# A change to a kernel

A Trainium2 kernel in raw Bass. Each change is traced through the code before it is run; then its result is given, and at the end why.

## The inputs

From the reference program:

~~~python
kernel_name = 'mk_xattn_ffn_d4_seqx_r8_f13c59'
~~~

The reference program's inputs, by name, type and shape:

~~~text
x: float32 [8, 256, 128]
ctx_1024: float32 [8, 256, 128]
mask_BxS2_ik0: int32 [8, 256]
mask_BxS2_bk0: bool [8, 256]
L0_xattn_W_Q: float32 [16, 128, 8]
L0_xattn_W_K: float32 [16, 128, 8]
L0_xattn_W_V: float32 [16, 128, 8]
L0_xattn_g_w: float32 [128, 128]
L0_xattn_g_b: float32 [128]
L0_xattn_out_w: float32 [128, 128]
L0_xattn_out_b: float32 [128]
L0_ffn_router_w: float32 [8, 128]
L0_ffn_router_b: float32 [8]
L0_ffn_w1: float32 [8, 512, 128]
L0_ffn_b1: float32 [8, 512]
L0_ffn_w2: float32 [8, 128, 512]
L0_ffn_b2: float32 [8, 128]
L1_xattn_w_cq: float32 [128]
L1_xattn_b_cq: float32 []
L1_xattn_w_c: float32 [128]
L1_xattn_b_c: float32 []
L1_xattn_w_q: float32 [128]
L1_xattn_b_q: float32 []
L1_xattn_W_l: float32 [128, 512]
L1_xattn_b_l: float32 [128]
L1_ffn_Wr: float32 [128, 8]
L1_ffn_Wu: float32 [7, 128, 512]
L1_ffn_Wg: float32 [7, 128, 512]
L1_ffn_Wd: float32 [7, 512, 128]
L1_ffn_Wu_s: float32 [128, 512]
L1_ffn_Wg_s: float32 [128, 512]
L1_ffn_Wd_s: float32 [512, 128]
L2_xattn_Wq: float32 [128, 128]
L2_xattn_bq: float32 [128]
L2_xattn_Wk: float32 [128, 128]
L2_xattn_bk: float32 [128]
L2_xattn_Wv: float32 [128, 128]
L2_xattn_bv: float32 [128]
L2_xattn_Wo: float32 [128, 128]
L2_xattn_bo: float32 [128]
L2_ffn_w1: float32 [512, 128]
L2_ffn_conv_w: float32 [512, 1, 3]
L2_ffn_conv_b: float32 [512]
L2_ffn_w2: float32 [128, 512]
L3_xattn_ln_x_w: float32 [128]
L3_xattn_ln_x_b: float32 [128]
L3_xattn_ln_l_w: float32 [128]
L3_xattn_ln_l_b: float32 [128]
L3_xattn_Wq: float32 [128, 512]
L3_xattn_Wkv: float32 [128, 1024]
L3_xattn_q_scale: float32 [64]
L3_xattn_k_scale: float32 [64]
L3_xattn_Wo: float32 [512, 128]
L3_xattn_ln_o_w: float32 [128]
L3_xattn_ln_o_b: float32 [128]
L3_ffn_router_w0: float32 [128, 32]
L3_ffn_wg0: float32 [32, 128, 64]
L3_ffn_wu0: float32 [32, 128, 64]
L3_ffn_wd0: float32 [32, 64, 128]
L3_ffn_router_w1: float32 [128, 32]
L3_ffn_wg1: float32 [32, 128, 64]
L3_ffn_wu1: float32 [32, 128, 64]
L3_ffn_wd1: float32 [32, 64, 128]
~~~

## The kernel

This version passes the check below. Parts that the changes do not touch are left out, as marked.

~~~python
from contextlib import ExitStack
import numpy as np
import concourse.bass as bass
from concourse import mybir
F32, BF16, I32, U32, U8 = mybir.dt.float32, mybir.dt.bfloat16, mybir.dt.int32, mybir.dt.uint32, mybir.dt.uint8
R32 = mybir.dt.float32r
ALU = mybir.AluOpType
ACT = mybir.ActivationFunctionType
AX = mybir.AxisListType
P = 128
B, S, D = 8, 256, 128
TILES = B * S // P
GROUPS = 4
GT = TILES // GROUPS
GN = GT * P
# ... lines 16 to 22 stand in the diff
        self.eng, self.sem, self.n, self.waited, self.told = eng, sem, 0, {}, None
    def wait_ge(self, sem, n):
        if n > self.waited.get(sem.name, 0):
            self.waited[sem.name] = n
            self.eng.wait_ge(sem, n)
    def step(self):
        self.n += 1
        self.told = (self.sem, self.n)
        return self.sem, 1
    def tell(self, sem, n):
        self.told = (sem, n)
        return sem, 1
    def settle(self):
        if self.told:
            self.wait_ge(*self.told)
class Arena:
    def __init__(self, ap, words, split_view):
        self.slab, self.split_view, self.words, self.at = ap, split_view, words, 0
    def cut(self, shape, dt=F32):
# ... lines 42 to 57 left out
        self.index, self.ap, self.clear, self.full, self.read = index, ap, clear, full, read
class Banks:
    def __init__(self, aps, full, read):
        self.aps, self.sems, self.reads = aps, full, read
        self.fulls, self.uses, self.held, self.at, self.by = [0] * 8, [0] * 8, set(), 0, {}
# ... lines 63 to 74 left out
        self.by[key] = b
        return b
    def give(self, b):
        self.held.discard(b.index)
# ... lines 79 to 82 left out
        self.index, self.ap, self.before, self.read = index, ap, before, None
class Buffers:
    def __init__(self, aps):
        self.aps, self.last, self.held, self.at, self.by = aps, [None] * len(aps), set(), 0, {}
    def take(self, *key):
        n = len(self.aps)
        while self.at % n in self.held:
            self.at += 1
        i = self.at % n
        self.at += 1
        self.held.add(i)
        self.by[key] = self.last[i] = Use(i, self.aps[i], self.last[i])
    def give(self, use, read):
        use.read = read
        self.held.discard(use.index)
    def __call__(self, *key):
        return self.by[key]
def build(nc, ins, out):
    ctx = ExitStack()
    with ctx:
        sems = {}
        def sem(name):
            if name not in sems:
                sems[name] = ctx.enter_context(nc.semaphore(name))
            return sems[name]
        def sb(name, shape, dt=F32):
            t = ctx.enter_context(nc.sbuf_tensor(name, shape, dt))
            return t[tuple(slice(None) for _ in shape)]
        T, V, A, G, Y = nc.tensor, nc.vector, nc.scalar, nc.gpsimd, nc.sync
# ... lines 112 to 115 left out
        xn = sb("xn", [P, TILES, D])
        xnT = sb("xnT", [P, TILES * P])
        ctxt = sb("ctxt", [P, TILES, D])
        ctxT = sb("ctxT", [P, TILES * P])
        ident = sb("ident", [P, P])
        identb = sb("identb", [P, P], BF16)
        ones = sb("ones", [P, P])
# ... lines 123 to 129 left out
        banks = Banks([b[:, :] for b in psum], [sem(f"bank_full{i}") for i in range(8)],
                      [sem(f"bank_read{i}") for i in range(8)])
        SIZES = {"A": 12288, "B": 12288, "C": 4384, "D": 3072, "E": 3880, "G": 4072, "W": 2328}
        slab = {}
        for k, n in SIZES.items():
            with nc.sbuf_tensor("split" + k, [P, n], R32) as t:
                split_view = t[:, :]
            slab[k] = Arena(sb("slab" + k, [P, n]), n, split_view)
# ... lines 138 to 145 stand in the diff
        x_v = ins["x"].rearrange("b (u p) d -> p (b u) d", p=P)
        c_v = ins["ctx_1024"].rearrange("b (u p) d -> p (b u) d", p=P)
        out_v = out.rearrange("b (u p) d -> p (b u) d", p=P)
        UNITS = {"L0x": 4, "L0f": 4, "L1x": 8, "L1f": 2, "L2x": 8, "L2f": 8, "L3x": 8, "L3f": 4}
        def loaded(name, n):
            return sem("in_" + name), 16 * n
        def load(name, dst, src):
            Y.dma_start(dst, src).then_inc(sem("in_" + name), 16)
        def done(name, u):
            if name == "L3x":
                return sem("l3x_added"), u + 1
            if name in ROUTED:
                return sem(name + "_added"), u + 1
            return banks(name, u, "last").read
        def x_ready(name, tiles):
# ... lines 161 to 163 left out
            before = LAYERS[k - 1]
            return done(before, (tiles * UNITS[before] - 1) // TILES)
        def tile_cols(t):
            return slice(t * P, (t + 1) * P)
        def pick_row(k):
            return identb[:, k:k + 1].to_broadcast([P, P])
        def rsqrt(n):
            v, i, y, t = rsq_v[:, 0:n], rsq_i[:, 0:n], rsq_y[:, 0:n], rsq_t[:, 0:n]
            dve.settle()
            V.tensor_scalar(i, v.bitcast(I32), 1, None, ALU.logical_shift_right).then_inc(*dve.step())
# ... lines 174 to 198 left out
        def norm_dve(name, u, n):
            ts = slice(u * n, (u + 1) * n)
            dve.wait_ge(*x_ready(name, (u + 1) * n))
            normalise(x[:, ts, :], xn[:, ts, :], n, (sem(name + "_xn"), u + 1))
        def norm_pe(name, u, n):
            b = banks.take(name, u, "xT")
            pe.wait_ge(*b.clear)
            pe.wait_ge(sem(name + "_xn"), u + 1)
            for k in range(n):
                t = T.transpose(b.ap[:, tile_cols(k)], xn[:, u * n + k, :], ident)
            t.then_inc(b.full[0])
        def norm_act(name, u, n):
            b = banks(name, u, "xT")
            act.wait_ge(*b.full)
            A.activation(xnT[:, u * n * P:(u + 1) * n * P], b.ap[:, 0:n * P], ACT.Copy).then_inc(*act.tell(*b.read))
        def add_to_x(name, u, n):
            b = banks(name, u, "last")
            ts = slice(u * n, (u + 1) * n)
            dve.wait_ge(*b.full)
            V.tensor_tensor(x[:, ts, :], b.ap[:, 0:n * P].rearrange("p (t d) -> p t d", t=n), x[:, ts, :],
                            ALU.add).then_inc(*dve.tell(*b.read))
        def nothing(u, yields):
            for _ in range(yields):
                yield
        def retention():
            H, HD = 16, 8
# ... lines 225 to 496 left out
        def router_dve(name, u, E, kind, coef, tmp):
            logits, top, ex, ssum = tmp
            b = banks(name, u, "logits")
            R = len(coef)
# ... lines 501 to 530 left out
        def router_act(name, u, R, tmp):
            for r in range(R):
                act.wait_ge(sem(name + "_below"), u * R + r + 1)
                A.activation(tmp[2], tmp[2], ACT.Exp).then_inc(*act.tell(sem(name + "_exp"), u * R + r + 1))
        def router_scratch(cut, E):
            return cut([P, GT, E]), cut([P, GT, 8]), cut([P, GT, E]), cut([P, GT])
        def split_x(name, u, xs):
            src = xnT[:, u * GN:(u + 1) * GN]
            V.tensor_copy(xs[0], src).then_inc(*dve.step())
            dve.settle()
            V.tensor_tensor(xs[1], src, xs[0].bitcast(F32), ALU.subtract).then_inc(
                *dve.tell(sem(name + "_split"), u + 1))
        def mm_split(b, w_hi, w_lo, xs):
            T.matmul(b.ap, w_hi, xs[0], start=True, stop=False, skip_group_check=True)
            T.matmul(b.ap, w_lo, xs[0], start=False, stop=False, skip_group_check=True)
            T.matmul(b.ap, w_hi, xs[1], start=False, stop=True, skip_group_check=True).then_inc(b.full[0])
        def moe_gelu():
            E, F = 8, 512
            FB = F // P
            BLK = E * FB
# ... lines 551 to 722 left out
            def wide(self, a):
                return a.unsqueeze(2).to_broadcast([P, self.T, self.E])
# ... lines 725 to 821 left out
                pool.wait_ge(sem(self.name + "_cleared"), 32)
# ... lines 823 to 844 left out
        def moe_swiglu():
            E, F, NB = 8, 512, 14
            FB = F // P
            N = "L1f"
            TU = 2 * GT
# ... lines 850 to 868 left out
                def weights(b):
                    n = u * NB + b
                    if n >= 4:
                        sync.wait_ge(*banks(N, (n - 4) // NB, "y", (n - 4) % NB).full)
                    elif n == 0:
                        sync.wait_ge(*done("L0x", 3))
                    Y.dma_start(ring[n % 4].rearrange("p a f -> p (a f)"),
                                ins["e1_w"][bass.ds(experts[b], 1), :, :].rearrange("e p f -> (e p) f")).then_inc(
                        sem(f"l1f_weights{n % 4}"), 16)
# ... lines 878 to 885 left out
                def store(b):
                    n = u * NB + b
                    sync.wait_ge(*banks(N, u, "y", b).read)
                    Y.dma_start(made_rows[u][b * P:(b + 1) * P, :], yb[n % 3]).then_inc(sem(f"l1f_stored{n % 3}"), 16)
# ... lines 890 to 914 left out
                    pe.wait_ge(sem(N + "_xn"), u + 1)
# ... lines 916 to 953 left out
                def turn(b):
                    n = u * NB + b
                    k = banks.take(N, u, "bT", b)
                    pe.wait_ge(*k.clear)
                    pe.wait_ge(sem(f"l1f_rows{b // (NB // 2)}"), 16 * (u + 1))
                    T.transpose(k.ap[:, 0:P], rowsb[:, b, :], ident).then_inc(k.full[0])
# ... lines 960 to 1000 left out
                normalise(x[:, tiles, :], xn[:, tiles, :], TU, (sem(N + "_xn"), u + 1))
# ... lines 1002 to 1051 left out
                        *(dve.tell(sem(N + "_added"), u + 1) if t == TU - 1 else dve.step()))
# ... lines 1053 to 1118 left out
                    pool.wait_ge(sem(N + "_added"), u)
# ... lines 1120 to 1295 left out
            def on_pool(u):
                yield from nothing(u, 8)
            return in_sync, on_pe, on_dve, on_act, on_pool
        def attention16():
            H, HD, C = 16, 8, 4
# ... lines 1301 to 1545 left out
                def evict(c):
                    ob = banks(N, u, "o", c)
                    act.wait_ge(*ob.full)
                    if u and c == 0:
                        act.wait_ge(*banks(N, u - 1, "oT", 1).full)
                    A.activation(OT[:, c, :], ob.ap[:, 0:S], ACT.Copy).then_inc(*act.tell(*ob.read))
# ... lines 1552 to 1591 left out
        def bitnet():
            F = 512
            FB = F // P
# ... lines 1595 to 1771 left out
            def on_act(u):
# ... lines 1773 to 1781 left out
                A.activation(z["xiT"], b.ap[:, 0:UN], ACT.Copy).then_inc(*act.tell(*b.read))
                b = banks(N, u, "dq")
                act.wait_ge(*b.full)
                A.activation(z["dq"], b.ap[:, 0:UN], ACT.Copy).then_inc(*act.tell(*b.read))
                yield
                for k in range(FB):
                    act.wait_ge(*banks(N, u, "h", k).read)
                    act.wait_ge(*win)
# ... lines 1790 to 1792 left out
                    A.activation(sT[:, k, :], sT[:, k, :], ACT.Silu).then_inc(
# ... lines 1794 to 1796 left out
                for t in range(UT):
# ... lines 1798 to 1803 left out
                    elif u:
                        act.wait_ge(*banks(N, u - 1, "last").full)
                    A.activation(hiTs[t], b.ap.bitcast(BF16)[:, 0:F], ACT.Copy).then_inc(*act.tell(*b.read))
                    yield
                yield
# ... lines 1809 to 1831 stand in the diff
            HB = H * HD // P
            N = "L3x"
            slab["B"].at = slab["W"].at = 0
            cut = slab["B"].cut
            W = cut([P, 2048])
# ... lines 1837 to 1841 left out
            win = loaded("att8", 5)
# ... lines 1843 to 1854 left out
            rs = ce([P, 4])
# ... lines 1856 to 1864 left out
            def in_sync():
# ... lines 1866 to 1878 left out
            def on_pe(u):
                z = sets[u % 2]
                K, Q, Vv = z["K"], z["Q"], z["V"]
# ... lines 1882 to 2019 left out
                V.memset(sets[0]["V"], 1.0).then_inc(*dve.tell(sem("l3x_ones"), 1))
# ... lines 2021 to 2088 left out
                    V.memset(sets[1]["V"], 1.0).then_inc(*dve.tell(sem("l3x_ones"), 2))
# ... lines 2090 to 2125 left out
            def on_act(u):
                z = sets[u % 2]
                K, Q = z["K"], z["Q"]
# ... lines 2129 to 2176 left out
                for n in range(H):
                    half = n % 2
                    for e in range(2):
# ... lines 2180 to 2188 left out
                        else:
                            A.activation(p, b.ap, ACT.Exp).then_inc(*act.tell(*b.read))
# ... lines 2191 to 2193 left out
                for i in range(2):
                    b = banks(N, u, "attT", i)
                    act.wait_ge(*b.full)
                    A.activation(atts[i], b.ap, ACT.Copy).then_inc(*act.tell(*b.read))
# ... lines 2198 to 2201 left out
            def on_pool(u):
                yield from nothing(u, 11)
                pool.wait_ge(sem("l3x_roots"), u + 1)
                for n in range(3):
                    pool.wait_ge(*banks(N, u, "kn", n).read)
                    scale(pool, n, pool.tell(sem("l3x_scaled_pool"), 3 * u + n + 1))
                yield
# ... lines 2209 to 2378 stand in the diff
            active, order = [], []
            def vacant(name, slabs):
                return not any(uses[n] & set(slabs) and finished[n] < UNITS[n] for n in LAYERS[:LAYERS.index(name)])
# ... lines 2382 to 2398 left out
            while start() or active:
                active.sort(key=lambda a: LAYERS.index(a[1]))
                for entry in list(active):
                    unit, n, second, _, u = entry
# ... lines 2403 to 2435 left out
        def sync_program():
            load("const", ident, ins["c_ident"])
            made["L0x"][0]()
            for g in range(GROUPS):
                load(f"x{g}", x[:, g * GT:(g + 1) * GT, :], x_v[:, g * GT:(g + 1) * GT, :])
                load(f"ctx{g}", ctxT[:, g * GN:(g + 1) * GN], ins["ctxT"][:, g * GN:(g + 1) * GN])
            load("ctxt", ctxt, c_v)
            load("route", before.bitcast(mybir.dt.uint16), ins["c_before"])
# ... lines 2444 to 2454 stand in the diff
                Y.dma_start(out_v[:, g * GT:(g + 1) * GT, :], x[:, g * GT:(g + 1) * GT, :]).then_inc(sem("stored"), 16)
            sync.wait_ge(sem("stored"), 16 * GROUPS)
        pe.wait_ge(*loaded("const", 1))
        pe.wait_ge(sem("constants"), 2)
        order = tensor_program()
        V.memset(ones, 1.0).then_inc(*dve.tell(sem("constants"), 1))
        dve.wait_ge(*loaded("const", 1))
        V.tensor_copy(identb, ident).then_inc(*dve.step())
        V.memset(onesb, 1.0).then_inc(*dve.tell(sem("constants"), 2))
        G.memset(zeros, 0.0).then_inc(*pool.tell(sem("zeroed"), 1))
# ... lines 2465 to 2468 left out
def constants():
    c = {}
    c["c_ident"] = np.eye(P, dtype=np.float32)
    H, HD = 16, 8
    half = HD // 2
# ... lines 2474 to 2480 left out
    mid = np.arange(S) - S // 2
# ... lines 2482 to 2496 left out
    one = np.uint16(0x3F80)
    c["c_row9"] = (np.arange(P)[None] % 32 == 9) * one
# ... lines 2499 to 2505 stand in the diff
    f = dict(constants())
    f["x"], f["ctx_1024"] = n["x"], n["ctx_1024"]
    f["ctxT"] = n["ctx_1024"].reshape(B * S, D).T
# ... lines 2509 to 2513 left out
    wide = lambda w: np.concatenate([w, np.zeros((w.shape[0], P - w.shape[1]), w.dtype)], axis=1)
# ... lines 2515 to 2527 left out
    in32 = lambda a: np.concatenate([a.reshape(-1, 16, 8), np.zeros((a.size // D, 16, 24), np.float32)],
                                    axis=2).reshape(-1, 4, P)
# ... lines 2530 to 2532 left out
    cols = np.stack([in32(n["L2_xattn_b" + c])[0] for c in "qk"])
# ... lines 2534 to 2538 left out
    f["b_conv"] = np.concatenate([n["L2_ffn_conv_w"].reshape(4, P, 3), n["L2_ffn_conv_b"].reshape(4, P, 1)],
                                 axis=2).transpose(1, 0, 2)
    f["l3_w"] = np.concatenate([n["L3_xattn_Wq"], n["L3_xattn_Wkv"],
                                n["L3_xattn_Wo"].reshape(4, P, D).transpose(1, 0, 2).reshape(P, -1)], axis=1)
    two = lambda v: np.tile(v, 2)
    f["l3_cols"] = np.stack([n["L3_xattn_ln_x_w"], n["L3_xattn_ln_x_b"], n["L3_xattn_ln_l_w"], n["L3_xattn_ln_l_b"],
                             two(n["L3_xattn_q_scale"]), two(n["L3_xattn_k_scale"])], axis=1)
# ... lines 2546 to 2554 stand in the diff
    import concourse.bacc as bacc
    from concourse.bass_utils import run_bass_kernel_spmd
# ... lines 2557 to 2564 left out
~~~

## The check

Each version is built for the chip and then run in the instruction-level simulator with its race detector on. The run must end, and the outputs must be finite and agree with the reference within bounds. A version can fail by a data race, a semaphore race, a deadlock, NaN or inf, wrong values, a read of memory that it has not written, or a refusal by the build. The simulator fills memory that was never written with NaN and refuses most reads of bytes that still belong to an earlier tile.

## Change 1, to the kernel above

~~~diff
--- before.py
+++ after.py
@@ -16,7 +16,7 @@
 EPS = 1e-5
 ROUND = 1.5 * 2.0 ** 23
 NEG = -1e9
-ROUTED = ("L1f",)
+ROUTED = ("L1f", "L3f")
 LAYERS = ("L0x", "L0f", "L1x", "L1f", "L2x", "L2f", "L3x", "L3f")
 class Lane:
     def __init__(self, eng, sem):
@@ -138,8 +138,9 @@
         keep, keep3 = slab["G"].cut, slab["W"].cut
         zeros, onesb, before = keep([P, P]), keep([P, P], BF16), keep([P, P], BF16)
         order8, blocks8 = keep([P, 8]), keep([1, 32])
+        after_route = slab["G"].at
         routed_rows, routed_made = {}, {}
-        for name, blocks, used in (("L1f", 15, 14),):
+        for name, blocks, used in (("L1f", 15, 14), ("L3f", 48, 48)):
             for u in range(2):
                 routed_rows[name, u] = nc.dram_tensor(f"{name}_rows{u}", (blocks * P, D), F32, kind="Internal").ap()
                 routed_made[name, u] = nc.dram_tensor(f"{name}_made{u}", (used * P, D), F32, kind="Internal").ap()
@@ -1809,23 +1810,6 @@
             def on_pool(u):
                 yield from nothing(u, 17)
             return in_sync, on_pe, on_dve, on_act, on_pool
-        def split3(dst, src, tmp, tells):
-            hi, mid, lo = dst
-            a, c = tmp
-            dve.settle()
-            V.tensor_copy(a, src).then_inc(*dve.step())
-            dve.settle()
-            V.tensor_copy(hi, a).then_inc(*dve.step())
-            V.tensor_tensor(c, src, a, ALU.subtract).then_inc(*dve.step())
-            dve.settle()
-            V.tensor_copy(a, c).then_inc(*dve.step())
-            dve.settle()
-            V.tensor_copy(mid, a).then_inc(*dve.step())
-            V.tensor_tensor(c, c, a, ALU.subtract).then_inc(*dve.step())
-            dve.settle()
-            V.tensor_copy(a, c).then_inc(*dve.step())
-            dve.settle()
-            V.tensor_copy(lo, a).then_inc(*dve.tell(*tells))
         def attention8():
             H, HD, M = 8, 64, 2 * S
             KT4 = M // P
@@ -2209,170 +2193,400 @@
                 yield from nothing(u, 22)
             return in_sync, on_pe, on_dve, on_act, on_pool
         def moe_small():
-            E, PAIRS = 32, 32
+            E, K, BR, CHUNK = 32, 2, 64, 4
+            SEG, TWO = 2 * GT, 2 * E
+            MORE = 16
             N = "L3f"
+            ORDER = (0, 1, 8, 2, 3, 9, 4, 5, 10, 6, 7, 11)
+            STEPS_ = len(ORDER)
             slab["A"].at = 0
             cut = slab["A"].cut
-            wg, wu, wd = cut([P, 4096]), cut([P, 4096]), cut([P, PAIRS, D])
-            wr = keep3([P, P])
-            selb = keep3([P, 16, P], BF16)
+            wg, wu, wd = cut([P, 4096]), cut([P, 4096]), cut([P, E, D])
+            wr = keep3([P, TWO])
+            rowsb = [slab["W"].cut([P, CHUNK, P]) for _ in range(3)]
             win = loaded("moe3", 5)
-            slab["G"].at = 0
+            slab["G"].at = after_route
             cut = slab["G"].cut
-            coef = [cut([P, GT, E]) for _ in range(2)]
-            tmp = router_scratch(cut, E)
-            parts = cut([P, GT, 3 * E])
-            tA, tB = cut([P, GT, E], BF16), tmp[2]
-            cTs = [[cut([3 * E, GN], BF16) for _ in range(2)] for _ in range(2)]
-            hs = [cut([P, GN]) for _ in range(3)]
-            xs = cut([P, GN], R32), slab["W"].cut([P, GN], R32)
-            ws = [slab["D"].cut([P, 2, P], R32) for _ in range(2)]
+            tables = cut([P, 160])
+            order, low, high = tables[:, 0:E], tables[:, 32:96], tables[:, 96:160]
+            d, ex, vs = cut([P, SEG, E]), cut([P, SEG, E]), cut([P, 512])
+            v = vs[:, 0:256].rearrange("p (s e) -> p s e", e=E)
+            slot = vs[:, 256:512].rearrange("p (t e) -> p t e", e=TWO)
+            below = vs[0:1, 0:512].rearrange("p (j e) -> p j e", e=E)
+            chosen = [cut([P, SEG, E], BF16) for _ in range(K)]
+            sel = cut([P, GT + 1, TWO], BF16)
+            nb, end, start, delta = cut([P, TWO]), cut([P, TWO]), cut([P, TWO]), cut([P, TWO])
+            best, less, who = cut([P, SEG]), cut([P, SEG]), [cut([P, SEG]) for _ in range(K)]
+            total, second, block = cut([P, SEG]), cut([P, SEG]), cut([1, MORE])
+            where = cut([P, K, SEG])
+            to = [cut([P, K, SEG], I32) for _ in range(2)]
+            expert = [cut([1, 2 * MORE], I32) for _ in range(2)]
+            coef = [cut([P, K, SEG]) for _ in range(2)]
+            rowsT = [cut([P, CHUNK * P]) for _ in range(2)]
+            hs = [cut([P, CHUNK * BR]) for _ in range(2)]
+            ring = [slab["D"].cut([P, 256]) for _ in range(4)] + [xnT[:, 1024 + 256 * k:1280 + 256 * k] for k in range(4)]
+            ys = [xnT[:, 512:1024], ctxT[:, 1536:2048]]
+            got = ctxT[:, 0:1536].rearrange("p (n d) -> p n d", d=D)
+            seg = lambda a: a.unsqueeze(2).to_broadcast([P, SEG, E])
+            turned = xnT[:, 0:512]
+            by_tile = lambda a: a.rearrange("p (t two) e -> p t (two e)", two=2)
+            sent, made_rows = [routed_rows[N, u] for u in range(2)], [routed_made[N, u] for u in range(2)]
             def in_sync():
                 sync.wait_ge(*done("L2x", 7))
                 load("moe3", wr, ins["r3_w"])
-                load("moe3", selb.rearrange("p a b -> p (a b)").bitcast(mybir.dt.uint16), ins["c_sel96"])
                 load("moe3", wg, ins["e3_g"])
                 load("moe3", wu, ins["e3_u"])
                 load("moe3", wd.rearrange("p a d -> p (a d)"), ins["e3_d"])
-            def on_pe(g):
-                cT = cTs[g % 2]
-                yield from nothing(g, 3)
-                norm_pe(N, g, GT)
-                yield
-                router_pe(N, g, wr, None, win)
-                yield from nothing(g, 3)
+                sync.wait_ge(*done("L2f", 7))
+                load("moe3", tables, ins["c_moe3"])
+            def rows_of(i):
+                return slice(ORDER[i] * CHUNK * P, (ORDER[i] + 1) * CHUNK * P)
+            def before_of(u, i, n):
+                return divmod(u * STEPS_ + i - n, STEPS_)
+            def on_sync(u):
+                def rows(i):
+                    m = u * STEPS_ + i
+                    if m > 2:
+                        w, k = before_of(u, i, 3)
+                        sync.wait_ge(*banks(N, w, "r", k).full)
+                    Y.dma_start(rowsb[m % 3], sent[u % 2][rows_of(i), :].rearrange("(j p) d -> p j d", p=P)).then_inc(
+                        sem(f"l3f_rows{m % 3}"), 16)
+                def store(i):
+                    m = u * STEPS_ + i
+                    sync.wait_ge(*banks(N, u, "y", i).read)
+                    if i == 0 and u > 1:
+                        sync.wait_ge(*done(N, u - 2))
+                    Y.dma_start(made_rows[u % 2][rows_of(i), :].rearrange("(j p) d -> p j d", p=P),
+                                ys[m % 2].rearrange("p (j d) -> p j d", d=D)).then_inc(sem(f"l3f_stored{m % 2}"), 16)
+                def weights(c):
+                    n = 4 * u + c
+                    if n:
+                        w, k = divmod(n - 1, 4)
+                        sync.wait_ge(*banks(N, w, "y", ORDER.index(8 + k)).full)
+                    for j in range(8):
+                        Y.dma_start(ring[j], ins["e3_w"][bass.ds(experts[8 * c + j], 1), :, :].rearrange(
+                            "e p f -> (e p) f")).then_inc(sem(f"l3f_weights{j}"), 16)
+                yield from nothing(u, 8)
+                sync.wait_ge(sem("l3f_expert"), u + 1)
+                experts = []
+                for k in range(0, 2 * MORE, 4):
+                    _, values = nc.values_load_multi_w_load_instructions(
+                        expert[u % 2][0:1, k:k + 4], engines=[mybir.EngineType.SP], min_val=0, max_val=TWO - 1,
+                        skip_runtime_bounds_check_because="a count of experts, held below their number on the chip")
+                    experts += list(values)
+                if u == 0:
+                    sync.wait_ge(*done("L2f", 7))
+                weights(0)
+                yield from nothing(u, 9)
+                sync.wait_ge(sem(f"{N}_sent{u % 2}"), 16 * K * SEG * (u // 2 + 1))
+                for i in range(3):
+                    rows(i)
+                yield
+                for i in range(STEPS_):
+                    if i > 1:
+                        store(i - 2)
+                    if 0 < i < STEPS_ - 2:
+                        rows(i + 2)
+                    if i > 3 and i % 3 == 1:
+                        weights(i // 3)
+                    yield
+                store(STEPS_ - 2)
+                yield
+                store(STEPS_ - 1)
+                yield
+                yield from nothing(u, 7)
+            def on_pe(u):
+                yield from nothing(u, 3)
+                b = banks.take(N, u, "xT")
+                pe.wait_ge(*b.clear)
+                pe.wait_ge(sem(N + "_xn"), u + 1)
+                for k in range(GT):
+                    t = T.transpose(b.ap[:, tile_cols(k)], xn[:, u * GT + k, :], ident)
+                t.then_inc(b.full[0])
+                yield
+                b = banks.take(N, u, "logits")
+                pe.wait_ge(*b.clear)
+                pe.wait_ge(*win)
+                pe.wait_ge(*banks(N, u, "xT").read)
+                for t in range(GT):
+                    m = T.matmul(b.ap[:, t * TWO:(t + 1) * TWO], turned[:, tile_cols(t)], wr, start=True, stop=True,
+                                 skip_group_check=True)
+                m.then_inc(b.full[0])
+                yield from nothing(u, 3)
+                b = banks.take(N, u, "count")
+                o = b.ap[:, 0:(GT + 1) * TWO].rearrange("p (t e) -> p t e", e=TWO)
+                pe.wait_ge(*b.clear)
+                pe.wait_ge(sem("l3f_chosen"), u + 1)
+                T.matmul(o, before, sel, start=True, stop=False, skip_group_check=True)
+                for k in range(1, GT + 1):
+                    m = T.matmul(o[:, k:GT + 1, :], onesb, sel[:, 0:GT + 1 - k, :], start=False, stop=k == GT,
+                                 skip_group_check=True)
+                m.then_inc(b.full[0])
+                yield
+                yield from nothing(u, 9)
+                def turn(i):
+                    m = u * STEPS_ + i
+                    b = banks.take(N, u, "r", i)
+                    pe.wait_ge(*b.clear)
+                    pe.wait_ge(sem(f"l3f_rows{m % 3}"), 16 * (m // 3 + 1))
+                    for j in range(CHUNK):
+                        t = T.transpose(b.ap[:, tile_cols(j)], rowsb[m % 3][:, j, :], ident)
+                    t.then_inc(b.full[0])
+                def weights_of(i, j, side):
+                    c, rs = ORDER[i], slice(64 * side, 64 * side + 64)
+                    if c < 8:
+                        p = CHUNK * c + j
+                        cols = slice((2 * p + side) * BR, (2 * p + side + 1) * BR)
+                        return wg[:, cols], wu[:, cols], wd[rs, p, :], win
+                    k = 2 * j + side
+                    return (ring[k][:, 0:64], ring[k][:, 64:128], ring[k][rs, 128:256],
+                            (sem(f"l3f_weights{k}"), 16 * (4 * u + c - 7)))
+                def up(i):
+                    m = u * STEPS_ + i
+                    b = banks.take(N, u, "gu", i)
+                    pe.wait_ge(*b.clear)
+                    pe.wait_ge(*banks(N, u, "r", i).read)
+                    for j in range(CHUNK):
+                        for k in range(2):
+                            for side in range(2):
+                                w = weights_of(i, j, side)
+                                pe.wait_ge(*w[3])
+                                t = T.matmul(b.ap[64 * side:64 * side + 64, (CHUNK * k + j) * BR:(CHUNK * k + j + 1) * BR],
+                                             w[k], rowsT[m % 2][:, (2 * j + side) * BR:(2 * j + side + 1) * BR],
+                                             start=j == 0 and k == 0, stop=True, skip_group_check=True)
+                    t.then_inc(b.full[0])
+                def down(i):
+                    m = u * STEPS_ + i
+                    b = banks.take(N, u, "y", i)
+                    pe.wait_ge(*b.clear)
+                    pe.wait_ge(*banks(N, u, "gu", i).read)
+                    for j in range(CHUNK):
+                        for side in range(2):
+                            rs = slice(64 * side, 64 * side + 64)
+                            t = T.matmul(b.ap[rs, tile_cols(j)], hs[m % 2][rs, j * BR:(j + 1) * BR],
+                                         weights_of(i, j, side)[2], start=j == 0, stop=True, skip_group_check=True)
+                    t.then_inc(b.full[0])
+                turn(0)
+                yield "next"
+                for i in range(STEPS_):
+                    if i + 1 < STEPS_:
+                        turn(i + 1)
+                    up(i)
+                    if i:
+                        down(i - 1)
+                    yield
+                down(STEPS_ - 1)
+                yield
+                yield from nothing(u, 8)
+            def choose(u):
+                b = banks(N, u, "logits")
+                lg = b.ap[:, 0:SEG * E].rearrange("p (s e) -> p s e", e=E)
+                rank = order.unsqueeze(1).to_broadcast([P, SEG, E])
+                dve.wait_ge(*b.full)
+                dve.settle()
+                V.reduce_max(best, lg, AX.X).then_inc(*dve.step())
+                dve.settle()
+                if u:
+                    dve.wait_ge(sem("l3f_exp"), 2 * u)
+                V.tensor_tensor(d, lg, seg(best), ALU.subtract).then_inc(*dve.tell(*b.read))
+                dve.settle()
+                V.scalar_tensor_tensor(v, d, 0.0, rank, ALU.is_ge, ALU.mult).then_inc(*dve.step())
+                dve.settle()
+                V.reduce_max(who[0], v, AX.X).then_inc(*dve.step())
+                dve.settle()
+                V.tensor_tensor(chosen[0], rank, seg(who[0]), ALU.is_equal).then_inc(*dve.step())
+                dve.settle()
+                dve.wait_ge(sem("l3f_exp"), 2 * u + 1)
+                V.scalar_tensor_tensor(d, chosen[0], -1e30, d, ALU.mult, ALU.add).then_inc(*dve.step())
+                dve.settle()
+                V.reduce_max(less, d, AX.X).then_inc(*dve.tell(sem("l3f_less"), u + 1))
+                dve.settle()
+                V.tensor_tensor(v, d, seg(less), ALU.subtract).then_inc(*dve.step())
+                dve.settle()
+                V.scalar_tensor_tensor(v, v, 0.0, rank, ALU.is_ge, ALU.mult).then_inc(*dve.step())
+                dve.settle()
+                V.reduce_max(who[1], v, AX.X).then_inc(*dve.step())
+                dve.settle()
+                V.tensor_tensor(chosen[1], rank, seg(who[1]), ALU.is_equal).then_inc(*dve.step())
+                dve.settle()
+                V.tensor_tensor(sel[:, 0:GT, :], by_tile(chosen[0]), by_tile(chosen[1]), ALU.add).then_inc(
+                    *dve.tell(sem("l3f_chosen"), u + 1))
+                dve.wait_ge(sem("l3f_exp"), 2 * u + 2)
+                V.reduce_sum(total, ex, AX.X).then_inc(*dve.step())
+                dve.settle()
+                V.reciprocal(total, total).then_inc(*dve.step())
+                dve.settle()
+                V.tensor_scalar(coef[u % 2][:, 0, :], total, 0.5, None, ALU.mult).then_inc(*dve.step())
+                dve.settle()
+                V.tensor_tensor(coef[u % 2][:, 1, :], coef[u % 2][:, 0, :], second, ALU.mult).then_inc(*dve.step())
+            def plan(u):
+                b = banks(N, u, "count")
+                o = b.ap[:, 0:(GT + 1) * TWO].rearrange("p (t e) -> p t e", e=TWO)
+                wide = lambda a: a.unsqueeze(1).to_broadcast([P, GT, TWO])
+                dve.wait_ge(*b.full)
+                V.tensor_scalar(nb, o[:, GT, :], 1.0 / BR, 31.5 / BR - 1.0, ALU.mult, ALU.add).then_inc(*dve.step())
+                dve.settle()
+                V.tensor_scalar(nb, nb, ROUND, ROUND, ALU.add, ALU.subtract).then_inc(*dve.step())
+                dve.settle()
+                V.tensor_scalar(nb, nb, 0.0, None, ALU.max).then_inc(*dve.step())
+                dve.settle()
                 for r in range(2):
-                    yield
-                    yield
-                    b = banks.take(N, g, "cT", r)
-                    pe.wait_ge(*b.clear)
-                    pe.wait_ge(sem("l3f_parts"), 2 * g + r + 1)
-                    for t in range(GT):
-                        m = T.transpose(b.ap[0:3 * E, tile_cols(t)], parts[:, t, :], ident)
-                    m.then_inc(b.full[0])
-                    yield
-                yield "next"
-                acc = None
-                def down(p):
-                    pe.wait_ge(*banks(N, g, "c", p).read)
-                    for t in range(GT):
-                        m = T.matmul(acc.ap[:, tile_cols(t)], hs[(g * PAIRS + p) % 3][:, tile_cols(t)], wd[:, p, :],
-                               start=p == 0 and t == 0, stop=p == PAIRS - 1, skip_group_check=True)
-                    m.then_inc(*((acc.full[0], 1) if p == PAIRS - 1 else (sem("l3f_down"), 1)))
-                pe.wait_ge(sem("L3f_split"), g + 1)
-                for p in range(PAIRS):
-                    if p == 0:
-                        acc = banks.take(N, g, "last", hold=True)
-                        pe.wait_ge(*acc.clear)
-                    bs = [banks.take(N, g, "g", p), banks.take(N, g, "u", p)]
-                    bc = banks.take(N, g, "c", p)
-                    for j, b in enumerate(bs):
-                        n = 2 * (g * PAIRS + p) + j
-                        pe.wait_ge(*b.clear)
-                        pe.wait_ge(sem("l3f_w"), n + 1)
-                        mm_split(b, ws[n % 2][:, 0, :], ws[n % 2][:, 1, :], xs)
-                    pe.wait_ge(*bc.clear)
-                    pe.wait_ge(*banks(N, g, "cT", p // 16).read)
-                    T.matmul(bc.ap, selb[0:3 * E, p % 16, :], cT[p // 16],
-                             start=True, stop=True, skip_group_check=True).then_inc(bc.full[0])
-                    if p > 1:
-                        down(p - 2)
-                    yield
-                down(PAIRS - 2)
-                down(PAIRS - 1)
-                banks.give(acc)
-                yield
-            def on_dve(g):
-                norm_dve(N, g, GT)
-                yield from nothing(g, 4)
-                if g == 0:
+                    g = slice(r * E, (r + 1) * E)
+                    V.tensor_tensor_scan(end[:, g], ones[:, 0:E], nb[:, g], 0.0, ALU.mult, ALU.add).then_inc(*dve.step())
+                dve.settle()
+                V.tensor_tensor(start, end, nb, ALU.subtract).then_inc(*dve.step())
+                dve.settle()
+                V.scalar_tensor_tensor(delta, start, float(BR), high, ALU.mult, ALU.add).then_inc(*dve.step())
+                dve.settle()
+                V.scalar_tensor_tensor(slot, o[:, 0:GT, :], BR - 0.5, wide(delta), ALU.is_ge, ALU.mult).then_inc(
+                    *dve.step())
+                dve.settle()
+                V.tensor_tensor(slot, slot, o[:, 0:GT, :], ALU.add).then_inc(*dve.tell(*b.read))
+                dve.settle()
+                V.tensor_tensor(slot, slot, wide(low), ALU.add).then_inc(*dve.step())
+                for k in range(K):
+                    dve.settle()
+                    V.tensor_tensor(by_tile(v), slot, by_tile(chosen[k]), ALU.mult).then_inc(*dve.step())
+                    dve.settle()
+                    V.reduce_sum(where[:, k, :], v, AX.X).then_inc(*dve.step())
+                dve.settle()
+                if u > 1:
+                    dve.wait_ge(*done(N, u - 2))
+                V.tensor_copy(to[u % 2], where).then_inc(*dve.tell(sem("l3f_to"), u + 1))
+                dve.settle()
+                for r in range(2):
+                    V.tensor_tensor(below, end[0:1, r * E:(r + 1) * E].unsqueeze(1).to_broadcast([1, MORE, E]),
+                                    blocks8[0:1, 0:MORE].unsqueeze(2).to_broadcast([1, MORE, E]),
+                                    ALU.is_le).then_inc(*dve.step())
+                    dve.settle()
+                    V.reduce_sum(block, below, AX.X).then_inc(*dve.step())
+                    dve.settle()
+                    V.tensor_scalar(expert[u % 2][0:1, r * MORE:(r + 1) * MORE], block, float(E - 1), float(r * E),
+                                    ALU.min, ALU.add).then_inc(
+                        *(dve.tell(sem("l3f_expert"), u + 1) if r else dve.step()))
+            def on_dve(u):
+                if u == 0:
                     dve.wait_ge(*done("L2f", 7))
-                if g:
-                    dve.wait_ge(*banks(N, g - 1, "cT", 1).full)
-                router_dve(N, g, E, "half", coef, tmp)
-                yield from nothing(g, 3)
-                for r in range(2):
-                    if r:
-                        dve.wait_ge(*banks(N, g, "cT", 0).full)
-                    split3([parts[:, :, j * E:(j + 1) * E] for j in range(3)], coef[r], (tA, tB),
-                           (sem("l3f_parts"), 2 * g + r + 1))
-                    yield
-                    yield
-                    yield
-                yield
-                dve.wait_ge(*banks(N, g, "xT").read)
-                if g:
-                    dve.wait_ge(*banks(N, g - 1, "u", PAIRS - 1).full)
-                split_x(N, g, xs)
-                for p in range(PAIRS):
-                    h = hs[(g * PAIRS + p) % 3]
-                    b = banks(N, g, "u", p)
+                    V.memset(sel, 0.0).then_inc(*dve.step())
+                norm_dve(N, u, GT)
+                yield from nothing(u, 4)
+                dve.wait_ge(*win)
+                choose(u)
+                yield from nothing(u, 3)
+                plan(u)
+                yield from nothing(u, 10)
+                yield
+                def evict(i):
+                    m = u * STEPS_ + i
+                    b = banks(N, u, "y", i)
                     dve.wait_ge(*b.full)
-                    dve.wait_ge(*banks(N, g, "g", p).read)
-                    V.tensor_tensor(h, b.ap, h, ALU.mult).then_inc(*dve.tell(*b.read))
-                    b = banks(N, g, "c", p)
-                    dve.wait_ge(*b.full)
-                    dve.settle()
-                    V.tensor_tensor(h, b.ap, h, ALU.mult).then_inc(*dve.tell(*b.read))
-                    yield
-                add_to_x(N, g, GT)
-                yield
-            def on_act(g):
-                yield from nothing(g, 3)
-                norm_act(N, g, GT)
-                yield
-                router_act(N, g, 2, tmp)
-                yield from nothing(g, 3)
-                for r in range(2):
-                    yield
-                    yield
-                    b = banks(N, g, "cT", r)
+                    if m > 1:
+                        dve.wait_ge(sem(f"l3f_stored{m % 2}"), 16 * (m // 2))
+                    V.tensor_copy(ys[m % 2], b.ap).then_inc(*dve.tell(*b.read))
+                for i in range(STEPS_):
+                    m = u * STEPS_ + i
+                    b = banks(N, u, "gu", i)
+                    dve.wait_ge(sem("l3f_silu"), m + 1)
+                    V.tensor_tensor(hs[m % 2], b.ap[:, 256:512], hs[m % 2], ALU.mult).then_inc(*dve.tell(*b.read))
+                    if i:
+                        evict(i - 1)
+                    yield
+                evict(STEPS_ - 1)
+                yield
+                yield from nothing(u, 6)
+                for t in range(GT):
+                    dve.wait_ge(sem(f"l3f_fetched{t}"), 64 * (u + 1))
+                    for k in range(4):
+                        n, g = u * GT + t, 2 * t + k // 2
+                        dve.settle()
+                        V.scalar_tensor_tensor(x[:, n, :], got[:, t % 3 * 4 + k, :], coef[u % 2][:, k % 2, g:g + 1],
+                                               x[:, n, :], ALU.mult, ALU.add).then_inc(
+                            *(dve.step() if k < 3 else dve.tell(sem("l3f_tile"), (GT - 1) * u + t + 1) if t < GT - 1 else
+                              dve.tell(sem(N + "_added"), u + 1)))
+                yield
+                yield
+            def on_act(u):
+                yield from nothing(u, 3)
+                b = banks(N, u, "xT")
+                act.wait_ge(*b.full)
+                if u == 0:
+                    act.wait_ge(*done("L2x", 7))
+                else:
+                    act.wait_ge(*banks(N, u - 1, "logits").full)
+                A.activation(turned, b.ap, ACT.Copy).then_inc(*act.tell(*b.read))
+                yield
+                act.wait_ge(*banks(N, u, "logits").read)
+                A.activation(ex, d, ACT.Exp).then_inc(*act.tell(sem("l3f_exp"), 2 * u + 1))
+                act.wait_ge(sem("l3f_less"), u + 1)
+                A.activation(second, less, ACT.Exp).then_inc(*act.tell(sem("l3f_exp"), 2 * u + 2))
+                yield from nothing(u, 4)
+                yield from nothing(u, 9)
+                def turned_rows(i):
+                    m = u * STEPS_ + i
+                    b = banks(N, u, "r", i)
                     act.wait_ge(*b.full)
-                    if g > 1:
-                        act.wait_ge(*banks(N, g - 2, "c", PAIRS - 1).full)
-                    A.activation(cTs[g % 2][r], b.ap[0:3 * E, :], ACT.Copy).then_inc(*act.tell(*b.read))
-                    yield
-                yield
-                for p in range(PAIRS):
-                    n = g * PAIRS + p
-                    b = banks(N, g, "g", p)
+                    if m > 1:
+                        w, k = before_of(u, i, 2)
+                        act.wait_ge(*banks(N, w, "gu", k).full)
+                    A.activation(rowsT[m % 2], b.ap, ACT.Copy).then_inc(*act.tell(*b.read))
+                turned_rows(0)
+                yield
+                for i in range(STEPS_):
+                    m = u * STEPS_ + i
+                    if i + 1 < STEPS_:
+                        turned_rows(i + 1)
+                    b = banks(N, u, "gu", i)
                     act.wait_ge(*b.full)
-                    if p >= 3:
-                        act.wait_ge(sem("l3f_down"), n - 2 - g)
-                    elif g:
-                        act.wait_ge(*banks(N, g - 1, "last").full)
-                    A.activation(hs[n % 3], b.ap, ACT.Silu).then_inc(*act.tell(*b.read))
-                    yield
-                yield
-            def on_pool(g):
-                def split_w(p, j):
-                    n = 2 * (g * PAIRS + p) + j
-                    w = ws[n % 2]
-                    src = (wg, wu)[j][:, tile_cols(p)]
-                    if n > 1:
-                        pool.wait_ge(*banks(N, (n // 2 - 1) // PAIRS, "gu"[j], (n // 2 - 1) % PAIRS).full)
-                    G.tensor_copy(w[:, 0, :], src).then_inc(*pool.step())
-                    pool.settle()
-                    G.tensor_tensor(w[:, 1, :], src, w[:, 0, :].bitcast(F32), ALU.subtract).then_inc(
-                        *pool.tell(sem("l3f_w"), n + 1))
-                yield from nothing(g, 14)
-                pool.wait_ge(*win)
-                if g == 0:
-                    pool.wait_ge(*done("L2f", 7))
-                split_w(0, 0)
-                split_w(0, 1)
-                for p in range(PAIRS):
-                    if p + 1 < PAIRS:
-                        split_w(p + 1, 0)
-                        split_w(p + 1, 1)
-                    yield
-                yield
-            return in_sync, on_pe, on_dve, on_act, on_pool
+                    if m > 1:
+                        w, k = before_of(u, i, 2)
+                        act.wait_ge(*banks(N, w, "y", k).full)
+                    A.activation(hs[m % 2], b.ap[:, 0:256], ACT.Silu).then_inc(*act.tell(sem("l3f_silu"), m + 1))
+                    yield
+                yield
+                yield from nothing(u, 8)
+            def on_pool(u):
+                yield from nothing(u, 8)
+                pool.wait_ge(sem("l3f_to"), u + 1)
+                if u == 0:
+                    pool.wait_ge(sem(N + "_cleared"), 32)
+                elif u > 1:
+                    for k in range(3):
+                        m = (u - 1) * STEPS_ - 1 - k
+                        pool.wait_ge(sem(f"l3f_rows{m % 3}"), 16 * (m // 3 + 1))
+                for t in range(GT):
+                    for k in range(4):
+                        G.indirect_dma_start(
+                            sent[u % 2], bass.IndirectOffsetOnAxis(
+                                ap=to[u % 2][:, k % 2, 2 * t + k // 2:2 * t + k // 2 + 1].bitcast(U32), axis=0),
+                            xn[:, u * GT + t, :], None).then_inc(sem(f"{N}_sent{u % 2}"), 16)
+                yield
+                yield from nothing(u, 9)
+                yield from nothing(u, STEPS_)
+                yield
+                yield
+                yield
+                yield
+                for k in range(2):
+                    m = (u + 1) * STEPS_ - 1 - k
+                    pool.wait_ge(sem(f"l3f_stored{m % 2}"), 16 * (m // 2 + 1))
+                if u:
+                    pool.wait_ge(*done(N, u - 1))
+                for t in range(GT):
+                    if t == 3:
+                        pool.wait_ge(sem("l3f_tile"), (GT - 1) * u + 1)
+                    for k in range(4):
+                        G.indirect_dma_start(
+                            got[:, t % 3 * 4 + k, :], None, made_rows[u % 2], bass.IndirectOffsetOnAxis(
+                                ap=to[u % 2][:, k % 2, 2 * t + k // 2:2 * t + k // 2 + 1].bitcast(U32),
+                                axis=0)).then_inc(sem(f"l3f_fetched{t}"), 16)
+                yield
+                yield from nothing(u, 4)
+            return in_sync, on_pe, on_dve, on_act, on_pool, on_sync
         made = {"L0x": retention(), "L0f": moe_gelu(), "L1x": bidaf(), "L1f": moe_swiglu(), "L2x": attention16(),
                 "L2f": bitnet(), "L3x": attention8(), "L3f": moe_small()}
         SLABS = {"L0x": ("B", "CE", ""), "L0f": ("A", "DW", ""), "L1x": ("", "E", ""), "L1f": ("B", "CD", ""),
                  "L2x": ("AE", "AE", ""), "L2f": ("", "CD", ""), "L3x": ("BW", "E", "CD"), "L3f": ("A", "G", "")}
-        STEPS = {"L0x": 1, "L0f": 2, "L1x": 1, "L1f": 1, "L2x": 1, "L2f": 1, "L3x": 1, "L3f": .75}
+        STEPS = {"L0x": 1, "L0f": 2, "L1x": 1, "L1f": 1, "L2x": 1, "L2f": 1, "L3x": 1, "L3f": 1}
         def tensor_program():
             uses = {n: set("".join(SLABS[n])) | set("" if n[1] == "3" else "G") for n in LAYERS}
             started, finished, asked = dict.fromkeys(LAYERS, 0), dict.fromkeys(LAYERS, 0), []
@@ -2444,11 +2658,12 @@
             load("route", order8, ins["c_order"])
             load("route", blocks8, ins["c_blocks"])
             sync.wait_ge(sem("zeroed"), 1)
-            for u in range(2):
-                rows = routed_rows["L1f", u]
-                n = rows.shape[0] // P
-                Y.dma_start(rows.rearrange("(n p) d -> p n d", p=P),
-                            zeros.unsqueeze(1).to_broadcast([P, n, P])).then_inc(sem("L1f_cleared"), 16)
+            for name in ROUTED:
+                for u in range(2):
+                    rows = routed_rows[name, u]
+                    n = rows.shape[0] // P
+                    Y.dma_start(rows.rearrange("(n p) d -> p n d", p=P),
+                                zeros.unsqueeze(1).to_broadcast([P, n, P])).then_inc(sem(name + "_cleared"), 16)
             stepwise(5, order)
             for g in range(GROUPS):
                 sync.wait_ge(*done("L3f", g))
@@ -2499,7 +2714,9 @@
     c["c_before"] = (p[:, None] < p[None, :]) * one
     c["c_order"] = np.broadcast_to(8.0 - np.arange(8, dtype=np.float32)[None], (P, 8))
     c["c_blocks"] = np.arange(32, dtype=np.float32)[None]
-    c["c_sel96"] = ((p[:, None] % 32 == np.arange(2048)[None, :] // 64) & (p[:, None] < 96)) * one
+    e = np.arange(64)
+    c["c_moe3"] = np.broadcast_to(np.concatenate([
+        32.0 - np.arange(32), 64.0 * e, 4096 - 64 + 1024 * (e // 32) - 64.0 * e])[None], (P, 160)).astype(np.float32)
     return c
 def layout(i):
     n = {k: np.asarray(v) for k, v in i.items()}
@@ -2546,9 +2763,11 @@
     f["l3_lno"] = np.broadcast_to(np.stack([n["L3_xattn_ln_o_w"], n["L3_xattn_ln_o_b"]])[None], (P, 2, D))
     keep = n["mask_BxS2_bk0"]
     f["bmask_row"], f["bmask_cols"] = np.broadcast_to(keep.reshape(1, -1), (P, B * S)), keep.reshape(TILES, P).T
-    f["r3_w"] = wide(np.concatenate([n["L3_ffn_router_w0"], n["L3_ffn_router_w1"]], axis=1))
+    f["r3_w"] = np.concatenate([n["L3_ffn_router_w0"], n["L3_ffn_router_w1"]], axis=1)
     for a, b in (("g", "wg"), ("u", "wu")):
         f["e3_" + a] = np.concatenate([n[f"L3_ffn_{b}{r}"] for r in range(2)]).transpose(1, 0, 2).reshape(D, -1)
+    g3, u3, d3 = (np.concatenate([n[f"L3_ffn_{w}{r}"] for r in range(2)]) for w in ("wg", "wu", "wd"))
+    f["e3_w"] = np.concatenate([g3, u3, np.concatenate([d3, d3], axis=1)], axis=2)
     f["e3_d"] = np.concatenate([n[f"L3_ffn_wd{r}"] for r in range(2)]).reshape(32, P, D).transpose(1, 0, 2).reshape(P, -1)
     return {k: np.ascontiguousarray(v) for k, v in f.items()}
 def kernel(**inputs):
~~~

### Trace

1. The diff in order.
- `ROUTED` gains `"L3f"`: `done` for it becomes `L3f_added`, u+1.
- `after_route` marks slab G; DRAM scratch is added, 48 blocks of 128 rows for `L3f_rows*` and `L3f_made*`.
- `split3` goes.
- `moe_small` is rewritten from dense to routed. It touches slabs A, W, G, D, `xnT`, `ctxT`, and the banks xT, logits, count, r, gu, y. Its semaphores include `l3f_exp`, `less`, `chosen`, `to`, `expert`, `rows0..2`, `stored0..1`, `weights0..7`, `fetched0..3`, `tile`, `silu` and `L3f_sent*`. It now returns a sixth program, `on_sync`.
- `STEPS["L3f"]` goes from .75 to 1.
- Clearing loops over `ROUTED`.
- `c_moe3`, `r3_w` and `e3_w` change in the inputs.

2. Loads. `win = loaded("moe3", 5)`: wr, wg, wu, wd and tables make 5 DMAs, 80. `tables` is 32+64+64 = 160 columns, matching `c_moe3`. `wr` is [128,64], matching `r3_w` without `wide`. W takes 64 + 3*512 = 1600 words against 128+1024+512 = 1664 before, so it shrinks. D takes 1024 against 512 words; its cursor is in left-out lines. The tables land after `done("L2f", 7)`, when G is free.

3. Routing values. `order` is 32..1, so the maximum of `(d>=0)*rank` picks one expert per segment. For count 64, `nb` is 1+0.492-1 = 0.492, rounding to 0; for 65 it is 0.508, giving 1; for 129 it is 1.508, giving 2; count 0 gives -1, held at 0. Could overflow exceed 16 blocks per router? 1024 assignments with two experts at 512 give 7+7 = 14, and the sum stays below 1024/64 = 16. An overflow slot is `o + 64e + 64*start + 4096 - 64 + 1024r - 64e`, that is 4096+1024r+64*start+(o-64), below 6144 = 48*128. In bounds.

4. The count matmul writes 5*64 = 320 columns with `start=True`; later ones add `onesb` products over `o[:, k:5]`. `sel[:,4]` is zeroed by the memset at u = 0, so `o[:,4]` holds totals. Does `sel` for u+1 overwrite a read? `plan(u)` waits count full earlier on VectorE. Closed.

5. Engine handoff. ScalarE reads `d` after logits.read; VectorE changes `d` only after `l3f_exp` 2u+1. `total` and `second` wait 2u+2. `below` aliases `v` and `slot` after settles. The r = 1 reduction into `block` follows a settle after the r = 0 `expert` write. Ordered.

6. PSUM. In `up`, each side's first matmul (j=0, k=0) starts its own 64 partitions, and the others write new columns. The Trainium skill's PSUM page says a start clears bits per bank and written quadrants, so side 0 (quadrants 0,1) and side 1 (2,3) do not disturb each other. In `down`, the two row tiles write different quadrants of one bank; the measured collision there is for one bank and one quadrant. VectorE reads gu after `l3f_silu`, so it does not meet ScalarE in the bank. Weight shapes: ring columns 0:64, 64:128 and 128:256 match `e3_w`; `d3` is doubled, so `rs` finds it on either half.

7. Ring counts within one unit. Rows(0..2) are issued first, m = 3 waits r(0).full. `store(0)` waits y(0).read. hs and rowsT have two slots, guarded by y(m-2).full and gu(m-2).full. `stored` waits 16*(m//2): m = 2 waits 16, m = 11 waits 80. `sent` needs 16*16 = 256 from 16 scatters. `fetched{t}` needs 64; tile 3 reuses slots 0..3 after `l3f_tile` 3u+1. All close.

8. Step numbers of one unit, counting yields. TensorE: xT at 3, logits at 4, count at 7, turn(0) and `yield "next"` at 17, loop 18..29, last down at 30. Vector: choose 4, plan 7, loop 18..29, adds 37. Pool: scatter 8, gather 34. Sync: experts and `weights(0)` at 8, rows at 17, loop 18..29, stores 30 and 31. Aligned inside a unit.

9. Two units on the sync queue. `weights(0)` of unit u+1 has n = 4(u+1), so `divmod(n - 1, 4)` is (u, 3), and it waits `banks(N, u, "y", ORDER.index(11)).full`: y index 11 of unit u, the last. Does unit u still need the sync queue by then? Its chunk 11 needs `weights(3)`, issued at i = 10 (step 28), and `rows(11)`, issued at i = 9 (step 27).

10. Suppose unit u+1 begins as unit u yields `"next"`, near step 18 of u. Its step 8 falls near step 26 of u, where i = 8. The sync queue then holds u's `store(6)` and `rows(10)`, then the wait for y(11) of u. Rows(11) and `weights(3)` of u stand behind it. TensorE stops at `l3f_rows2` for index 11, or at `l3f_weights0` for chunk 11; y(11).full never comes. The queue is in order, so the wait is circular.

11. Can the start be later? Lines 2382 to 2398 and 2403 to 2435 of the scheduler are left out. The removed code helps: its pool `split_w(0, 0)` of g+1 waited for the last pair of g, but sat at step 14, just after `"next"` at step 13. That placement suits a scheduler that overlaps a preamble up to `"next"` and holds there; a free overlap past `"next"` would have put that wait before g's own later `split_w` issues. The new cross-unit weight wait sits at step 8, before `"next"` at 17, so such a hold does not protect it. A gap of about 21 ticks or more, forced by L3x supplying two units per L3f unit, would. L3f starts only once slab G is free of L2f.

12. Remaining places. `L3f_cleared` receives 2*16 = 32 as waited. Pool for u > 1 waits the last three `rows` of u-2 before scattering. `to` is rewritten after `done(N, u - 2)`. Live sync registers reach 32 plus a remainder; the Trainium skill does not give a limit.

13. Weighing. Arithmetic, slots and semaphore counts close. The open fault is the ring refill of the next unit, queued on sync ahead of the refills and row loads that the current unit still needs. It stops the machine whenever two L3f units overlap by the preamble, which `"next"` appears meant to allow. The forecast is a deadlock, with the unseen scheduler as the remaining doubt.

Verdict before the run: it deadlocks (chance of passing: 45 in 100).

### Result

The version passed the check. It also gave the right result on a Trainium2 chip.

## Why change 1 passed

A near version failed with a semaphore race:

~~~text
SemaphoreRace: DVE (I-13871) waits for semaphore $224 L3f_fetched0 >= 64, which can be met by Pool (I-18722) (incremented it to 16), Pool (I-18725) (incremented it to 32), Pool (I-18728) (incremented it to 48), Pool (I-18731) (incremented it to 64) and also by Pool (I-18746) (incremented it to 144), Pool (I-18749) (incremented it to 160), Pool (I-18752) (incremented it to 176), Pool (I-18755) (incremented it to 192): on hardware the wait may pass after either.
~~~

From that version to this one:

~~~diff
--- before.py
+++ after.py
@@ -2256,5 +2256,5 @@
                     sync.wait_ge(*banks(N, u, "y", i).read)
                     if i == 0 and u > 1:
-                        sync.wait_ge(sem(N + f"_fetched{u % 2}"), 16 * K * SEG * (u // 2))
+                        sync.wait_ge(*done(N, u - 2))
                     Y.dma_start(made_rows[u % 2][rows_of(i), :].rearrange("(j p) d -> p j d", p=P),
                                 ys[m % 2].rearrange("p (j d) -> p j d", d=D)).then_inc(sem(f"l3f_stored{m % 2}"), 16)
@@ -2496,5 +2496,5 @@
                 yield from nothing(u, 6)
                 for t in range(GT):
-                    dve.wait_ge(sem(f"{N}_fetched{u % 2}"), 16 * K * (SEG * (u // 2) + 2 * t + 2))
+                    dve.wait_ge(sem(f"l3f_fetched{t}"), 64 * (u + 1))
                     for k in range(4):
                         n, g = u * GT + t, 2 * t + k // 2
@@ -2579,5 +2579,5 @@
                             got[:, t % 3 * 4 + k, :], None, made_rows[u % 2], bass.IndirectOffsetOnAxis(
                                 ap=to[u % 2][:, k % 2, 2 * t + k // 2:2 * t + k // 2 + 1].bitcast(U32),
-                                axis=0)).then_inc(sem(f"{N}_fetched{u % 2}"), 16)
+                                axis=0)).then_inc(sem(f"l3f_fetched{t}"), 16)
                 yield
                 yield from nothing(u, 4)
~~~

The near version broke at the gather of finished rows. Pool issues four `G.indirect_dma_start` per tile, and those of tiles 0, 1 and 2 can all be in flight before `if t == 3` holds Pool.

The near version put all sixteen on `{N}_fetched{u % 2}`, and VectorE waited for running counts on it: with `K` = 2 and `SEG` = 8, 64, 128, 192 and 256 in units 0 and 1, of which only 256 is everything outstanding. The message shows `>= 64` met by the increments to 16..64 (first four DMAs, tile 0) and also by those to 144..192 (ninth to twelfth, tile 2). The rule, from the Trainium skill's DMA page and the message: DMAs in flight together finish in no fixed order, so a partial count on a semaphore that they share does not say which landed.

Here each tile has `l3f_fetched{t}`, and `64 * (u + 1)` is its whole outstanding total. Reuse by the next unit is ordered by `pool.wait_ge(*done(N, u - 1))`, because `L3f_added` follows all four waits on VectorE. Slots 0..3 of `got` are refilled only after `l3f_tile`. The store's `done(N, u - 2)` follows from the renaming: it still implies that the fetches landed.

The trace in hindsight. Steps 10 and 13 went wrong, and step 11 leaned the same way on scheduler lines that are left out; the counts of step 9 are true. The in-order chain is correct as a conditional: `weights(0)` of u+1 ahead of u's `rows(11)` and `weights(3)` would stop both. Step 10 began with "Suppose unit u+1 begins as unit u yields `"next"`", though nothing printed fixes that offset. Step 11 itself computed that a gap of about 21 ticks is safe, yet step 13 let the supposition decide. The pass shows that the harmful overlap does not occur in this build; the actual offset is not printed.

Step 7 closed `fetched{t}` with "needs 64", without asking whether other DMAs in flight raise the same semaphore or what orders the next unit's increments. The names `l3f_fetched{t}`, the target `64 * (u + 1)` and `pool.wait_ge(*done(N, u - 1))` answer both from the printed code. Its counts are right.

To carry over. When several DMAs in flight raise one semaphore, check that every increment a wait does not count is ordered after that wait or after the increments that it counts. A deadlock that needs an assumed overlap of units remains a possibility, not a finding, until the offset is shown.
